# A change to a kernel

A Trainium2 kernel in raw Bass. Each change is traced through the code before it is run; then its result is given, and at the end why.

## The inputs

From the reference program:

~~~python
kernel_name = 'mk_perceiver_d2_seqx_r2_4e9af7'
~~~

The reference program's inputs, by name, type and shape:

~~~text
x: float32 [2, 128, 512]
ctx_1024: float32 [2, 2048, 512]
mask_Bx1xSxS2_ff0: float32 [2, 1, 128, 2048]
L0_xattn_cos: float32 [2048, 32]
L0_xattn_sin: float32 [2048, 32]
L0_xattn_ln_lat_g: float32 [512]
L0_xattn_ln_lat_b: float32 [512]
L0_xattn_ln_ctx_g: float32 [512]
L0_xattn_ln_ctx_b: float32 [512]
L0_xattn_Wq: float32 [512, 1024]
L0_xattn_Wkv: float32 [512, 2048]
L0_xattn_Wo: float32 [1024, 512]
L0_xattn_bo: float32 [512]
L0_attn_wq: float32 [512, 512]
L0_attn_bq: float32 [512]
L0_attn_wk: float32 [512, 512]
L0_attn_bk: float32 [512]
L0_attn_wv: float32 [512, 512]
L0_attn_bv: float32 [512]
L0_attn_wp: float32 [512, 512]
L0_attn_bp: float32 [512]
L0_ffn_weight: float32 [512, 512]
L1_xattn_wo_w: float32 [512, 512]
L1_xattn_wo_b: float32 [512]
L1_attn_query_mat: float32 [512, 16, 64]
L1_attn_key_mat: float32 [512, 16, 64]
L1_attn_value_mat: float32 [512, 16, 64]
L1_attn_linear_m1: float32 [1024, 512]
L1_ffn_W1: float32 [8, 512, 2048]
L1_ffn_b1: float32 [8, 2048]
L1_ffn_W2: float32 [8, 2048, 512]
L1_ffn_b2: float32 [8, 512]
L1_ffn_Wr: float32 [512, 8]
L1_ffn_br: float32 [8]
~~~

## The kernel

This version passes the check below. Parts that the changes do not touch are left out, as marked.

~~~python
from contextlib import ExitStack
import concourse.bass as bass
from concourse import mybir
F32 = mybir.dt.float32
F32R = mybir.dt.float32r
ACT = mybir.ActivationFunctionType
ALU = mybir.AluOpType
AX = mybir.AxisListType
P = 128
NB = 2
D = 512
KD = D // P
# ... lines 13 to 20 left out
NQ = 4
# ... lines 22 to 38 left out
def program(nc, I, out):
    top = ExitStack()
    with top:
# ... lines 42 to 63 left out
        def place(name, shape, kb, dt=F32):
            return nc.alloc_sbuf_tensor_at(name, shape, dt, offset=floor + int(kb * 1024))
# ... lines 66 to 81 left out
        with nc.Block() as block:
            @block.sync
            def _(sp):
                for b in range(NB):
                    sp.dma_start(resid[:, b, :], I["x"][b]).then_inc(consts_in, 16)
                sp.dma_start(ident[:], I["ident"]).then_inc(consts_in, 16)
            @block.vector
            def _(dve):
                dve.memset(ones_row[:], 1.0).then_inc(ones_set, 1)
        cross_attention_rotary(nc, I, locals())
        behind_cross_attention(nc, I, locals())
        stored = sem("stored")
        with nc.Block() as block:
            @block.sync
            def _(sp):
                for b in range(NB):
                    sp.dma_start(out[b], resid[:, b, :]).then_inc(stored, 16)
                sp.wait_ge(stored, 16 * NB)
def behind_cross_attention(nc, I, env):
    sem = env["sem"]
    place = env["place"]
    env["x1_k"] = place("x1_k", [P, 2, S], 141)
    env["x1_mask"] = place("x1_mask", [P, NB, S], 157)
    env["x1_val"] = place("x1_val", [P, 2, NCH, P], 173)
    env["sa1_wq"], env["sa1_wk"] = (place(f"sa1_{n}", [P, KD, 1024], kb) for n, kb in (("wq", 0), ("wk", 16)))
    env["sa1_wv"], env["sa1_wp"] = place("sa1_wv", [P, KD, 1024], 141), place("sa1_wp", [P, 8, D], 157)
    env["sa1_wp_in"] = sem("sa1_wp_in")
    env["w1_raw"], env["w2_raw"] = place("w1_raw", [P, 2, KD, 512], 32), place("w2_raw", [P, 2, 4, D], 48)
    env["w1_in"], env["w2_in"] = ([sem(f"{n}_in{r}") for r in range(2)] for n in ("w1", "w2"))
    env["mo_b2"] = place("mo_b2", [E_MOE, D], 138.5)
    latents(nc, I, env)
def cross_attention_rotary(nc, I, env):
    sem, sb_in, ps_in = env["sem"], env["sb_in"], env["ps_in"]
    resid, ident, ones_row = env["resid"], env["ident"], env["ones_row"]
    normed, normed_T, norm_both = env["normed"], env["normed_T"], env["norm_both"]
    consts_in = env["consts_in"]
    ln_stats, ln_mv, ln_var, ln_std, ln_rstd = (env["ln_" + n] for n in ("stats", "mv", "var", "std", "rstd"))
    ln_s = env["ln_sem"]
    NC = NB * 4
    NT = NC * NQ
    QT = 2 * TOK
    with ExitStack() as st:
# ... lines 124 to 130 stand in the diff
        s = {n: sem("x0_" + n) for n in names}
        s_wq, s_wk = ([s[f"{n}_in{i}"] for i in range(2)] for n in ("wq", "wk"))
        place = env["place"]
        NWB = 7
        wv_raw = place("wv_raw", [P, NWB, 2, 512], 0)
# ... lines 136 to 141 stand in the diff
        slabs = sb_in(st, "slabs", [P, 88 * 256 + (env["floor"] - env["base"]) // 4])
        ctx_hi = sb_in(st, "ctx_hi", [P, 2, KD, 512], F32R)
        ctx_lo = sb_in(st, "ctx_lo", [P, 2, KD, 512], F32R)
        ctx_raw = sb_in(st, "ctx_raw", [P, 4, D])
        tabs = sb_in(st, "tabs", [P, 2, 512])
        vals = sb_in(st, "vals", [P, 4, H * DH0])
        q_T = sb_in(st, "q_T", [P, NQ, 2, TOK])
        turned = sb_in(st, "turned", [P, 2, 2, 512])
        part = sb_in(st, "part", [P, 2, 512])
        prob = sb_in(st, "prob", [P, 2, 4, 512])
        attn_first = sb_in(st, "attn_T0", [P, 8, P])
        ones = sb_in(st, "ones_col", [P, DH0])
        vecs = sb_in(st, "vecs", [P, 4 * KD])
        lat_g, lat_b = vecs[:, 0:KD], vecs[:, KD:2 * KD]
        ctx_g, ctx_b = vecs[:, 2 * KD:3 * KD], vecs[:, 3 * KD:4 * KD]
        cst = sb_in(st, "cst", [P, 4, 6])
        cmv = sb_in(st, "cmv", [P, 2, 4, 2])
        cva = sb_in(st, "cva", [P, 4])
        csd = sb_in(st, "csd", [P, 4])
        crs = sb_in(st, "crs", [P, 2, 4])
        xst = sb_in(st, "xst", [P, NB, 6])
        xmv = sb_in(st, "xmv", [P, NB, 2])
        xva = sb_in(st, "xva", [P, NB])
        xsd = sb_in(st, "xsd", [P, NB])
        xrs = sb_in(st, "xrs", [P, NB])
        wq = vals[:].rearrange("p c n -> p (c n)").rearrange("p (g k n) -> p g k n", g=NQ, k=KD)
        summed = norm_both[:].rearrange("p a n -> p (a n)").rearrange("p (h t) -> p h t", h=H)
        attn = attn_first[:], ctx_raw[:, 0:2, :].rearrange("p a d -> p (a d)").rearrange("p (k t) -> p k t", k=8)
        den = q_T[:].rearrange("p g a t -> p (g a) t")[:, :, 0:P]
        bo = env["causal"]
        a_of = {"A11": (0, 0, 0), "A12": (0, 1, 0), "A22": (0, 1, 1),
                "S2": (1, 0, 0), "S4": (1, 1, 0), "S3": (1, 0, 1), "S1": (1, 1, 1)}
        w_of = {"B11": 0, "T1": 1, "T2": 2, "T3": 3, "T4": 4, "B21": 5, "B22": 6}
        NWD = 5
        full = {n: ctx_full[:, 2 * kh:2 * kh + 2, 256 * th:256 * th + 256]
                for n, kh, th in (("A11", 0, 0), ("A12", 1, 0), ("A21", 0, 1), ("A22", 1, 1))}
        k_ps = ps_in(st, "k_ps", [P, 2, 512])
        u_ps = ps_in(st, "u_ps", [P, 4, 512])
        o_ps = ps_in(st, "o_ps", [P, 2, 512])
        block = st.enter_context(nc.Block())
        @block.sync
        def _(sp):
            def load_ctx(n):
                if n >= 1:
                    sp.wait_ge(s["ctp"], 4 * n)
                sp.dma_start(ctx_raw[:], I["ctx_rows"][n * 512:(n + 1) * 512, :]
                             .rearrange("(c p) d -> p c d", p=P)).then_inc(s["ctx_in"], 16)
            def load_tab(n):
                if n >= 1:
                    sp.wait_ge(s["rope"], 24 * n)
                c = n % 4
                sp.dma_start(tabs[:], I["rot_tabs"][c * P:(c + 1) * P, :]
                             .rearrange("p (a n) -> p a n", a=2)).then_inc(s["tab_in"], 16)
            def load_wq(g):
                sp.dma_start(wq[:, g, :, :], I["wq_rows"][g * P:(g + 1) * P, :]
                             .rearrange("p (k n) -> p k n", k=KD)).then_inc(s_wq[g // 2], 16)
            def load_wv(i, to):
                sp.dma_start(wv_raw[:, to, :, :], I["wv_rows"][i * P:(i + 1) * P, :]
                             .rearrange("p (k n) -> p k n", k=2)).then_inc(s["wv_in"], 16)
            def load_wk(t):
# ... lines 202 to 209 stand in the diff
                load_wq(g)
            load_wk(0)
            load_wk(1)
            load_tab(0)
            for i, to in ((0, "B11"), (2, "T3"), (3, "B22"), (1, "B21")):
                load_wv(i, w_of[to])
            load_ctx(1)
# ... lines 217 to 228 stand in the diff
            sp.wait_ge(s["bo_added"], NB)
            sp.dma_start(env["causal"][:], I["causal4"]).then_inc(env["small_in"], 16)
            sp.wait_ge(s["v_mm"], 2 * NWB * NC)
            sp.dma_start(wo[:], rows4("wo0")).then_inc(s["wo_in"], 16)
            for n, w in env["sa0_w"].items():
                sp.dma_start(w[:], rows4("sa0_" + n)).then_inc(env["sa0_w_in"], 16)
            sp.wait_ge(s["k_mm"], 2 * NT)
            for n in ("sa0_bias", "sa0_bp", "sa0_bv", "sa0_rc", "sa0_rs"):
                sp.dma_start(env[n][:], I[n]).then_inc(env["sa0_w_in"], 16)
            sp.dma_start(env["sgn_w"][:], rows4("sgn_w")).then_inc(env["sa0_w_in"], 16)
        def stats(dve, n):
            dve.wait_ge(s["ctx_in"], 16 * (n + 1))
            for c in range(4):
                dve.bn_stats(cst[:, c, :], ctx_raw[:, c, :]).then_inc(s["c_step"], 1)
        def spread(dve, n):
            dve.wait_ge(s["c_step"], 13 * n + 4)
            for c in range(4):
                dve.bn_aggr(cmv[:, n % 2, c, :], cst[:, c, :]).then_inc(s["c_step"], 1)
            dve.wait_ge(s["c_step"], 13 * n + 8)
            dve.tensor_scalar(cva[:], cmv[:, n % 2, :, 1], EPS, None, ALU.add).then_inc(s["c_var"], 1)
        def center(dve, n):
            dve.wait_ge(s["c_std"], n + 1)
            dve.reciprocal(crs[:, n % 2, :], csd[:]).then_inc(s["c_step"], 1)
            dve.wait_ge(s["c_step"], 13 * n + 9)
            for c in range(4):
                dve.tensor_scalar(ctx_raw[:, c, :], ctx_raw[:, c, :], cmv[:, n % 2, c, 0:1],
                                  crs[:, n % 2, c:c + 1], ALU.subtract, ALU.mult).then_inc(s["c_step"], 1)
        def root(act, n):
            act.wait_ge(s["c_var"], n + 1)
            act.activation(csd[:], cva[:], ACT.Sqrt).then_inc(s["c_std"], 1)
        @block.vector
        def _(dve):
            def low_v(j):
                dve.wait_ge(s["part_hi"], j + 3 if j else 1)
                dve.wait_ge(s["prepared"], (2, 3, 5, 5, 5)[j])
                dve.tensor_tensor(wv_lo[:, j, :, :], wv_raw[:, j, :, :], wv_hi[:, j, :, :],
                                  ALU.subtract).then_inc(s["part_lo"], 1)
            def low_k(t):
                dve.wait_ge(s["wk_hi"], t + 1)
                dve.tensor_tensor(wk_lo[:, t % 2, :, :], wk_raw[:, t % 2, :, :], wk_hi[:, t % 2, :, :],
                                  ALU.subtract).then_inc(s["wk_lo"], 1)
            def sums(n):
                dve.wait_ge(s["csplit"], 4 * n + 4)
                for m, (dst, a, b, op) in enumerate((("A22", "A21", "A22", ALU.add), ("A21", "A11", "A21", ALU.subtract),
                                                     ("A11", "A22", "A11", ALU.subtract),
                                                     ("A12", "A12", "A11", ALU.subtract))):
                    if m:
                        dve.wait_ge(s["part_sum"], 4 * n + m)
                    dve.tensor_tensor(full[dst], full[a], full[b], op).then_inc(s["part_sum"], 1)
            def low_s(n):
                for u in range(2):
                    dve.wait_ge(s["part_hi"], NWB + 2 * n + u + 1)
                    ks = slice(2 * u, 2 * u + 2)
                    dve.tensor_tensor(s_lo[:, ks, :], ctx_full[:, ks, :], s_hi[:, ks, :],
                                      ALU.subtract).then_inc(s["part_lo"], 1)
            def add_products(n, ip):
# ... lines 285 to 287 left out
                dve.wait_ge(s["v_kept"], 2 * v + 1)
                dve.wait_ge(s["v_mm"], NWB * v + 2)
                dve.tensor_tensor(c12, u_ps[:, 1, :], c11, ALU.add).then_inc(s["v_sum"], 1)
                dve.wait_ge(s["v_mm"], NWB * v + 3)
                dve.wait_ge(s["v_sum"], 5 * v + 1)
                dve.tensor_tensor(c22, u_ps[:, 2, :], c12, ALU.add).then_inc(s["v_sum"], 1)
                dve.wait_ge(s["v_mm"], NWB * v + 4)
                dve.wait_ge(s["v_sum"], 5 * v + 2)
                dve.tensor_tensor(c22, u_ps[:, 3, :], c22, ALU.add).then_inc(s["v_sum"], 1)
                dve.wait_ge(s["v_mm"], NWB * v + 6)
                dve.tensor_tensor(c21, u_ps[:, 2, :], c12, ALU.add).then_inc(s["v_sum"], 1)
                dve.wait_ge(s["v_mm"], NWB * v + 7)
                dve.tensor_tensor(c12, u_ps[:, 3, :], c12, ALU.add).then_inc(s["v_sum"], 1)
# ... lines 301 to 308 left out
                dve.tensor_tensor(turned[:, r, 0, :], k_ps[:, 0, :], cos, ALU.mult).then_inc(s["rope"], 1)
                dve.tensor_tensor(turned[:, r, 1, :], k_ps[:, 0, :], sin, ALU.mult).then_inc(s["rope"], 1)
            def turn_second(t):
                r = t % 2
                cos, sin = tabs[:, 0, :], tabs[:, 1, :]
                dve.wait_ge(s["k_mm"], 2 * t + 2)
                if t >= 1:
                    dve.wait_ge(s["rope"], 6 * t)
                dve.tensor_tensor(part[:, 0, :], k_ps[:, 1, :], sin, ALU.mult).then_inc(s["rope"], 1)
                dve.tensor_tensor(part[:, 1, :], k_ps[:, 1, :], cos, ALU.mult).then_inc(s["rope"], 1)
                dve.wait_ge(s["rope"], 6 * t + 3)
                dve.tensor_tensor(turned[:, r, 0, :], turned[:, r, 0, :], part[:, 0, :],
                                  ALU.subtract).then_inc(s["rope"], 1)
                dve.wait_ge(s["rope"], 6 * t + 4)
                dve.tensor_tensor(turned[:, r, 1, :], turned[:, r, 1, :], part[:, 1, :],
                                  ALU.add).then_inc(s["rope"], 1)
            def clip(t):
                for i in range(4):
                    dve.wait_ge(s["exped"], 4 * t + i + 1)
                    dve.tensor_scalar(prob[:, t % 2, i, :], prob[:, t % 2, i, :], LO_CLIP, HI_CLIP,
                                      ALU.max, ALU.min).then_inc(s["clipped"], 1)
            def add(b):
                dve.wait_ge(s["y"], b + 1)
                dve.wait_ge(s["bo_added"], b + 1)
                dve.tensor_tensor(resid[:, b, :], k_ps[:, b, :], resid[:, b, :], ALU.add).then_inc(s["added"], 1)
            dve.memset(ones[:], 1.0).then_inc(env["ones_set"], 1)
            dve.wait_ge(consts_in, 48)
            step = Chain(dve, s["x_step"])
            for b in range(NB):
                step(dve.bn_stats(xst[:, b, :], resid[:, b, :]))
            for b in range(NB):
                step(dve.bn_aggr(xmv[:, b, :], xst[:, b, :]))
            dve.tensor_scalar(xva[:], xmv[:, :, 1], 1.0 + EPS, EPS * EPS, ALU.mult, ALU.add).then_inc(s["x_var"], 1)
            dve.wait_ge(s["x_std"], 1)
            step(dve.reciprocal(xrs[:], xsd[:]))
            for b in range(NB):
                dve.tensor_scalar(normed[:, b, :], resid[:, b, :], xmv[:, b, 0:1], xrs[:, b:b + 1],
                                  ALU.subtract, ALU.mult).then_inc(s["x_ln"], 1)
            stats(dve, 0)
# ... lines 348 to 380 stand in the diff
                    dve.wait_ge(s["bo_in"], 16)
                    for b in range(NB):
                        dve.tensor_tensor(resid[:, b, :], resid[:, b, :], bo[:], ALU.add).then_inc(s["bo_added"], 1)
                if t == 18:
                    dve.wait_ge(s["den_out"], 2)
                    for u in range(2):
                        half = den[:, 4 * u:4 * u + 4, :]
                        dve.reciprocal(half, half).then_inc(s["recip"], 1)
                if t == 19:
                    for u in range(2):
                        dve.wait_ge(s["recip"], u + 1)
                        dve.wait_ge(s["o_out"], u + 1)
                        half = attn[0][:, 4 * u:4 * u + 4, :]
                        dve.tensor_tensor(half, half, den[:, 4 * u:4 * u + 4, :], ALU.mult).then_inc(s["normalised"], 1)
            for k in range(8):
                if k % 4 == 0:
                    dve.wait_ge(s["weighed"], NT - 2 if k == 0 else NT)
                cols = slice((k % 4) * P, (k % 4) * P + P)
                dve.wait_ge(s["den_mm"], 2 + k // 4 + 1)
                dve.reciprocal(den[:, k, :], u_ps[:, 2 + k // 4, cols]).then_inc(s["recip"], 1)
                dve.wait_ge(s["recip"], 2 + k + 1)
                dve.tensor_tensor(attn[1][:, k, :], o_ps[:, k // 4, cols], den[:, k, :],
                                  ALU.mult).then_inc(s["normalised"], 1)
                if k == 4:
                    add(0)
                    dve.wait_ge(s["added"], 1)
                    dve.bn_stats(ln_stats[:, 0, :], resid[:, 0, :]).then_inc(ln_s["ln_step"], 1)
                elif k == 5:
                    dve.wait_ge(ln_s["ln_step"], 1)
                    dve.bn_aggr(ln_mv[:, 0, :], ln_stats[:, 0, :]).then_inc(ln_s["ln_step"], 1)
                    dve.wait_ge(ln_s["ln_step"], 2)
                    dve.tensor_scalar(ln_var[:, 0:1], ln_mv[:, 0, 1:2], EPS, None, ALU.add).then_inc(ln_s["var"], 1)
            dve.wait_ge(ln_s["std"], 1)
            dve.reciprocal(ln_rstd[:, 0:1], ln_std[:, 0:1]).then_inc(ln_s["ln_step"], 1)
            dve.wait_ge(ln_s["ln_step"], 3)
            dve.tensor_scalar(normed[:, 0, :], resid[:, 0, :], ln_mv[:, 0, 0:1], ln_rstd[:, 0:1],
                              ALU.subtract, ALU.mult).then_inc(ln_s["ln"], 1)
            add(1)
        @block.scalar
        def _(act):
# ... lines 421 to 426 left out
            def high_k(t):
                act.wait_ge(s_wk[t % 2], 16 * (t // 2 + 1))
                if t >= 2:
                    act.wait_ge(s["k_mm"], 2 * (t - 1))
                act.activation(wk_hi[:, t % 2, :, :], wk_raw[:, t % 2, :, :], ACT.Copy).then_inc(s["wk_hi"], 1)
# ... lines 432 to 436 left out
            def context(n, k, bank):
                i = 4 * n + k
                act.wait_ge(s["ctp"], i + 1)
                if n >= 1:
                    act.wait_ge(s["v_mm"], 2 * NWB * n)
                if n >= 2:
                    act.wait_ge(s["k_mm"], 8 * (n - 1))
                for dst in (ctx_full[:, k, :], ctx_hi[:, n % 2, k, :]):
                    ins = act.activation(dst, u_ps[:, bank, :], ACT.Identity, bias=ctx_b[:, k:k + 1],
                                         scale=ctx_g[:, k:k + 1])
                ins.then_inc(s["cfull"], 1)
            def queries(g):
                act.wait_ge(s["q_mm"], g + 1)
                act.activation(q_T[:, g, :, :], k_ps[:, g % 2, :].rearrange("p (a t) -> p a t", a=2), ACT.Copy,
                               scale=0.125).then_inc(s["q_out"], 1)
            def keep_products(n, ip):
                v = 2 * n + ip
                c11 = vals[:, ip, 0:512]
                act.wait_ge(s["v_mm"], NWB * v + 1)
                if n >= 1:
                    act.wait_ge(s["weighed"], 4 * n)
                act.activation(c11, u_ps[:, 0, :], ACT.Copy).then_inc(s["v_kept"], 1)
                act.wait_ge(s["v_sum"], 5 * v + 1)
                act.wait_ge(s["v_mm"], NWB * v + 5)
                act.activation(c11, u_ps[:, 0, :], ACT.Copy).then_inc(s["v_kept"], 1)
            def exponent(t):
                for i in range(4):
                    act.wait_ge(s["score"], 4 * t + i + 1)
                    if t >= 2:
                        act.wait_ge(s["weighed"], t - 1)
                        act.wait_ge(s["summed"], 4 * (t - 1))
                    act.activation(prob[:, t % 2, i, :], u_ps[:, i, :], ACT.Exp).then_inc(s["exped"], 1)
            act.wait_ge(s["x_var"], 1)
            act.activation(xsd[:], xva[:], ACT.Sqrt).then_inc(s["x_std"], 1)
            act.wait_ge(s["vecs_in"], 16)
            for k in range(KD):
                act.wait_ge(s["xT"], k // 2 + 1)
                act.activation(normed_T[:, k, :], k_ps[:, k // 2, (k % 2) * TOK:(k % 2 + 1) * TOK], ACT.Identity,
                               bias=lat_b[:, k:k + 1], scale=lat_g[:, k:k + 1]).then_inc(s["xT_out"], 1)
            root(act, 0)
            queries(0)
            for k in range(KD):
                context(0, k, k)
# ... lines 480 to 489 stand in the diff
                    for k in range(KD):
# ... lines 491 to 497 stand in the diff
                        high_v(w)
                if t < NT and r == 0:
                    high_s(n)
                if t == 18:
                    for u in range(2):
                        act.wait_ge(s["weighed"], 16)
                        act.activation(attn[0][:, 4 * u:4 * u + 4, :],
                                       o_ps[:, u, :].rearrange("p (a t) -> p a t", a=4),
                                       ACT.Copy).then_inc(s["o_out"], 1)
                    for u in range(2):
                        act.wait_ge(s["den_mm"], u + 1)
                        act.activation(den[:, 4 * u:4 * u + 4, :], u_ps[:, 2 + u, :].rearrange("p (a t) -> p a t", a=4),
                                       ACT.Copy).then_inc(s["den_out"], 1)
                if t < NT and r == 2:
                    keep_products(n, 1)
                if t >= 1:
                    exponent(t - 1)
                if t < NT and r == 1:
                    keep_products(n, 0)
            act.wait_ge(ln_s["var"], 1)
            act.activation(ln_std[:, 0:1], ln_var[:, 0:1], ACT.Sqrt).then_inc(ln_s["std"], 1)
            act.wait_ge(ln_s["T"], 1)
            act.activation(normed_T[:, :, 0:P], u_ps[:, 0, :].rearrange("p (k t) -> p k t", k=KD),
                           ACT.Copy).then_inc(ln_s["T_out"], 1)
        @block.gpsimd
        def _(pool):
            def split(n, k):
                i = 4 * n + k
                pool.wait_ge(s["cfull"], i + 1)
                pool.tensor_tensor(ctx_lo[:, n % 2, k, :], ctx_full[:, k, :], ctx_hi[:, n % 2, k, :],
                                   ALU.subtract).then_inc(s["csplit"], 1)
            def add_up(t):
                n, g = t // 4, t % 4
                to = summed[:, 4 * g:4 * g + 4, :]
                pool.wait_ge(s["clipped"], 4 * t + 4)
                if t == 16:
                    pool.wait_ge(s["den_mm"], 2)
                for j in range(4 if t < NT - 1 else 2):
# ... lines 536 to 561 left out
            for t in range(NT + 1):
                n, r = t // 4, t % 4
                ahead = t < NT and n + 1 < NC
# ... lines 565 to 586 left out
        def _(pe):
# ... lines 588 to 596 left out
            def queries(g):
                pe.wait_ge(s_wq[g // 2], 32)
                if g < 2:
                    pe.wait_ge(s["xT_out"], KD)
                else:
                    pe.wait_ge(s["q_out"], g - 1)
                for a in range(2):
                    for k in range(KD):
                        ins = pe.matmul(k_ps[:, g % 2, a * TOK:(a + 1) * TOK], wq[:, g, k, a * P:(a + 1) * P],
                                        normed_T[:, k, :], start=(k == 0), stop=(k == KD - 1))
                ins.then_inc(s["q_mm"], 1)
            def product(n, ip, a, w, bank, start, stop):
                src, kh, th = a_of[a]
                rows = slice(256 * th + ip * P, 256 * th + ip * P + P)
                for kk in range(2):
                    k = 2 * kh + kk
                    hi, lo = ((ctx_hi[:, n % 2, k, rows], ctx_lo[:, n % 2, k, rows]),
                              (s_hi[:, k, rows], s_lo[:, k, rows]))[src]
                    for part_a, part_b in ((hi, wv_hi), (hi, wv_lo), (lo, wv_hi)):
                        ins = pe.matmul(u_ps[:, bank, :], part_a, part_b[:, w_of[w], kk, :],
                                        start=(start and kk == 0 and part_a is hi and part_b is wv_hi),
                                        stop=(stop and kk == 1 and part_a is lo), skip_group_check=True)
                ins.then_inc(s["v_mm"], 1)
            def values(n, ip):
                v = 2 * n + ip
                if ip == 1:
                    pe.wait_ge(s["v_sum"], 5 * v)
                    pe.wait_ge(s["v_kept"], 2 * v)
                for bank, (a, w) in enumerate((("A11", "B11"), ("S2", "T2"), ("S3", "T3"), ("S1", "T1"))):
                    if ip == 0:
                        pe.wait_ge(s["exped"], 16 * n + bank + 1)
                    if n == 0 and ip == 0:
                        pe.wait_ge(s["part_lo"], (1, 3, 4, 4)[bank])
                    if bank == 1:
                        pe.wait_ge(s["part_lo"], NWD + 2 * n + 2)
                    if v == 9 and bank >= 2:
                        pe.wait_ge(s["den_out"], bank - 1)
                    product(n, ip, a, w, bank, True, True)
                pe.wait_ge(s["v_kept"], 2 * v + 1)
                pe.wait_ge(s["prepared"], 7)
                product(n, ip, "A12", "B21", 0, False, True)
                pe.wait_ge(s["v_sum"], 5 * v + 2)
                product(n, ip, "A22", "T4", 2, False, True)
                pe.wait_ge(s["v_sum"], 5 * v + 3)
                product(n, ip, "S4", "B22", 3, False, True)
# ... lines 642 to 648 stand in the diff
                        pe.wait_ge(s["q_out"], 4)
                if t >= 1:
                    pe.wait_ge(s["rope"], 6 * (t - 1) + 2 * a + 2)
                for k in range(KD):
                    ins = split_matmul(pe, k_ps[:, a, :], wk_hi[:, t % 2, k, a * P:(a + 1) * P],
                                       wk_lo[:, t % 2, k, a * P:(a + 1) * P], ctx_hi[:, n % 2, k, :],
                                       ctx_lo[:, n % 2, k, :], k == 0, k == KD - 1)
                ins.then_inc(s["k_mm"], 1)
            def scores(t):
                n, g = t // 4, t % 4
                b = n // 4
                pe.wait_ge(s["rope"], 6 * t + 6)
                if t == 0:
                    pe.wait_ge(s["cfull"], KD)
                else:
                    pe.wait_ge(s["exped"], 4 * t)
                if t % 4 == 1:
                    pe.wait_ge(s["v_sum"], 10 * (n + 1))
                    pe.wait_ge(s["v_kept"], 4 * (n + 1))
                if t % 4 == 2 and n + 1 < NC:
                    pe.wait_ge(s["cfull"], 4 * (n + 1) + 4)
                for j in range(4):
                    cols = slice(j * P, (j + 1) * P)
                    for a in range(2):
                        for i in range(4):
                            rows = slice(32 * i, 32 * i + 32)
                            ins = pe.matmul(u_ps[:, i, cols], turned[rows, t % 2, a, cols],
                                            q_T[rows, g, a, b * P:(b + 1) * P], start=(a == 0), stop=(a == 1))
                            if j == 3 and a == 1:
                                ins.then_inc(s["score"], 1)
            def weigh(t):
                n, g = t // 4, t % 4
                c = n % 4
                pe.wait_ge(s["clipped"], 4 * t + 4)
                if g == 0:
                    pe.wait_ge(s["v_sum"], 10 * (n + 1))
                    pe.wait_ge(s["v_kept"], 4 * (n + 1))
                if t == 16:
# ... lines 687 to 696 left out
            def denominators(b):
                by_pair = summed.rearrange("p (a r) t -> p a r t", r=2)
                for u in range(2):
                    pe.wait_ge(s["summed"], 64 if b == 0 else 4 * (NT - 2) if u == 0 else 4 * (NT - 1) + 2)
# ... lines 701 to 704 left out
                    if rest:
                        for j in (2, 3):
                            for i in range(4):
                                r, col = i % 2, (2 + i // 2) * P
                                ins = pe.matmul(u_ps[64 * r:64 * r + 64, 3, col:col + P], ones[:],
                                                prob[:, (NT - 1) % 2, i, j * P:(j + 1) * P], start=False,
# ... lines 711 to 730 left out
            queries(0)
            for k in range(KD):
                transposes(0, k, k)
            queries(1)
            queries(2)
            queries(3)
            for t in range(NT + 1):
                n, r = t // 4, t % 4
                if t < NT:
                    if r == 3 and n + 1 < NC:
# ... lines 741 to 743 left out
                    if t == 18:
                        pe.wait_ge(s["v_sum"], 5 * 9)
# ... lines 746 to 753 left out
                if t < NT and r == 1:
                    values(n, 0)
            pe.wait_ge(s["rope"], 6 * NT)
# ... lines 757 to 759 left out
            weigh(NT - 1)
            pe.wait_ge(s["exped"], 4 * NT)
# ... lines 762 to 768 left out
def latents(nc, I, env):
    sem, ps_in, place = env["sem"], env["ps_in"], env["place"]
    resid, ident, ones_row, normed, normed_T = (env[n] for n in ("resid", "ident", "ones_row", "normed", "normed_T"))
    ln_stats, ln_mv, ln_var, ln_std, ln_rstd = (env["ln_" + n] for n in ("stats", "mv", "var", "std", "rstd"))
# ... lines 773 to 783 left out
    x = {n: sem("x1_" + n) for n in
         ("score", "gate", "masked", "top", "exped", "pT", "act_out", "dve_out", "pv", "den", "spread",
# ... lines 786 to 801 left out
    wr, br, b1, before = (env["mo_small"][n] for n in ("wr", "br", "b1", "before"))
# ... lines 803 to 812 left out
    with ExitStack() as st:
# ... lines 814 to 882 left out
        def _(sp):
            def load_keys(n):
                if n >= 2:
                    sp.wait_ge(x["score"], 4 * (4 * (n - 2) + 4))
                sp.dma_start(k_raw[:, n % 2, :], I["ctx_T"][n * P:(n + 1) * P, :]).then_inc(s_k[n % 2], 16)
            def load_values(n):
                if n >= 2:
                    sp.wait_ge(x["pv"], 4 * (n - 2) + 4)
                sp.dma_start(val[:, n % 2, :, :], I["ctx_heads"][n * P:(n + 1) * P, :]
                             .rearrange("p (c n) -> p c n", c=NCH)).then_inc(s_v[n % 2], 16)
            rows = lambda n: I[n].rearrange("(k p) n -> p k n", p=P)
            for n in range(2):
                load_keys(n)
                sp.dma_start(mask[:, n, :], I["mask"][n]).then_inc(s_m[n], 16)
# ... lines 897 to 900 left out
            sp.dma_start(wo_row[:], I["wo1_row"]).then_inc(w_in, 16)
            sp.dma_start(env["mo_b2"][:], I["b2"]).then_inc(env["small_in"], 16)
# ... lines 903 to 915 left out
            for U in range(2):
                for raw, name, got in ((env["w1_raw"], "w1", env["w1_in"]), (env["w2_raw"], "w2", env["w2_in"])):
                    sp.dma_start(raw[:, U, :, :], I[name][U * P:(U + 1) * P, :]
                                 .rearrange("p (k n) -> p k n", k=4)).then_inc(got[U], 16)
            def load(e, j):
                U = e * NU + j
                sp.wait_ge(mo["w1_lo"], U - 1)
                sp.dma_start(w1_raw[:, j % 2, :, :], I["w1"][bass.ds(U * P, P), :]
                             .rearrange("p (k n) -> p k n", k=KD)).then_inc(s1[j % 2], 16)
                sp.wait_ge(mo["w2_lo"], U - 1)
                sp.dma_start(w2_raw[:, j % 2, :, :], I["w2"][bass.ds(U * P, P), :]
# ... lines 927 to 934 left out
        def _(pool):
# ... lines 936 to 949 left out
            for b in range(NB):
                for n in (1, 3):
# ... lines 952 to 954 left out
                    part_of = sc1[:, b, n * D:(n + 1) * D].rearrange("p (h t) -> p h t", h=4)
                    pool.tensor_tensor(part_of, part_of, rden1[:, b, 4 * n:4 * n + 4].unsqueeze(2)
                                       .broadcast_to([P, 4, P]), ALU.mult).then_inc(a1["scaled_pool"], 1)
        @block.tensor
        def _(pe):
# ... lines 960 to 1022 left out
            def signs(j, b, ks):
                pe.wait_ge(s["T_out"], j + 1)
                pe.wait_ge(s["signed"], 1)
                for part_of in (sg_hi, sg_lo):
                    if part_of is sg_lo:
                        pe.wait_ge(s["sg_lo"], b + 1)
                    for k in ks:
                        ins = pe.matmul(bk[b][:, 1, :], part_of[b][:, k, :], sgn_r[:, k, :],
                                        start=(k == 0 and part_of is sg_hi), stop=(k == KD - 1 and part_of is sg_lo))
# ... lines 1032 to 1089 left out
            def widen(n):
                pe.wait_ge(x["spread"], n + 1)
# ... lines 1092 to 1323 left out
            with pe.Fori(0, E // 2 - 1) as i:
                for half in range(2):
                    expert(i * 2 + half + 1, 1 - half)
            expert(E - 1, 1, last=True)
        @block.scalar
        def _(act):
# ... lines 1330 to 1358 left out
            def exp(i):
                n, half, a = i // 8, i % 8 // 4, i % 4
                if i % 8 == 0:
                    act.wait_ge(x["top"], n + 1)
                    if n >= 2:
                        act.wait_ge(x["spread"], n - 1)
                cut = x_sc[:, n % 2, a, half * (S // 2):(half + 1) * (S // 2)]
                act.activation(cut, cut, ACT.Exp, bias=x_neg[:, n % 2, a:a + 1],
                               accum_out=x_den[:, n % 2, half, a:a + 1]).then_inc(x["exped"], 1)
# ... lines 1368 to 1397 left out
            def high_norm1(b):
                act.wait_ge(s["T_out"], 7 + b)
                half = slice(b * P, (b + 1) * P)
                act.activation(n_hi[:, :, half], normed_T[:, :, half], ACT.Copy).then_inc(a1["n_hi"], 1)
# ... lines 1402 to 1516 left out
        def _(dve):
# ... lines 1518 to 1608 left out
            def denominators(n):
# ... lines 1610 to 1617 left out
                dve.tensor_copy(x_wide[:, o, :].rearrange("p (a d) -> p a d", a=4),
                                x_rden[:, o, :].unsqueeze(2).broadcast_to([P, 4, DHS])).then_inc(x["spread"], 1)
            def normalise(n):
                b, g = n // 4, n % 4
                half = x_T[:, g, b * P:(b + 1) * P]
                dve.wait_ge(x["wide_out"], n + 1)
                dve.tensor_tensor(half, half, o_ps[:, n % 2, 0:P], ALU.mult).then_inc(x["normed"], 1)
# ... lines 1625 to 1633 left out
            def scaled1(b, n):
                dve.wait_ge(a1["exped"], 16 * b + 4 * n + 4)
                dve.reciprocal(rden1[:, b, 4 * n:4 * n + 4], den1[:, b, 4 * n:4 * n + 4]).then_inc(a1["recip"], 1)
                if n % 2 == 0:
                    dve.wait_ge(a1["recip"], 4 * b + n + 1)
                    part_of = sc1[:, b, n * D:(n + 1) * D].rearrange("p (h t) -> p h t", h=4)
                    dve.tensor_tensor(part_of, part_of, rden1[:, b, 4 * n:4 * n + 4].unsqueeze(2)
# ... lines 1641 to 1651 left out
            def low_norm1(b):
                dve.wait_ge(a1["n_hi"], b + 1)
                half = slice(b * P, (b + 1) * P)
                dve.tensor_tensor(n_lo[:, :, half], normed_T[:, :, half], n_hi[:, :, half],
# ... lines 1656 to 1703 left out
            def low_x(b):
                dve.wait_ge(mo["x_hi"], b + 1)
                part_of = slice(b * P, (b + 1) * P)
                dve.tensor_tensor(x_lo[:, :, part_of], bk[1][:, 2 + b, :].rearrange("p (k t) -> p k t", k=KD),
                                  x_hi[:, :, part_of], ALU.subtract).then_inc(mo["x_lo"], 1)
# ... lines 1709 to 1866 left out
            with dve.Fori(0, E // 2 - 1) as i:
                for half in range(2):
                    e = i * 2 + half
                    for j in range(NU):
                        unit(e + 1, j)
                        if j == 0:
                            combine(e, half)
# ... lines 1874 to 1878 left out
def kernel(**inputs):
# ... lines 1880 to 1890 left out
    wv = x["L0_xattn_Wkv"][:, 1024:].reshape(2, 2, 128, 2, 512).transpose(3, 0, 2, 1, 4).reshape(4 * 128, 1024)
    tab = lambda a: np.tile(a.T.reshape(32, 4, 512).transpose(1, 0, 2), (1, 4, 1)).reshape(4 * 128, 512)
    def twice(row):
        a = np.zeros((128, row.size), np.float32)
        a[0] = a[32] = row
        return a
    theta = 1.0 / np.float32(10000.0) ** (np.float32(2.0) * np.arange(16, dtype=np.float32) / np.float32(32))
    angle = np.arange(128, dtype=np.float32)[:, None] * theta[None, :].astype(np.float32)
    rope = np.cos(angle).astype(np.float32), np.sin(angle).astype(np.float32)
    arrays = {
        "x": x["x"], "ident": np.eye(128, dtype=np.float32), "vecs": vecs, "wq_rows": wq,
        "rot_tabs": np.concatenate([tab(x["L0_xattn_cos"]), tab(x["L0_xattn_sin"])], axis=1),
        "ctx_rows": x["ctx_1024"].reshape(4096, 512),
        "wk_rows": wk, "wv_rows": wv, "wo0": x["L0_xattn_Wo"],
        "bo0": np.tile(x["L0_xattn_bo"], (128, 1)),
        "causal4": np.tile(np.where(np.tril(np.ones((128, 128), bool)), 0, MASKED).astype(np.float32), (1, 4)),
        "sa0_wq": x["L0_attn_wq"].T, "sa0_wk": x["L0_attn_wk"].T, "sa0_wv": x["L0_attn_wv"].T,
        "sa0_wp": x["L0_attn_wp"].T,
        "sa0_bias": twice(np.concatenate([x["L0_attn_bq"], x["L0_attn_bk"]])),
        "sa0_bp": np.tile(x["L0_attn_bp"], (128, 1)), "sa0_bv": x["L0_attn_bv"].reshape(4, 128).T,
        "sa0_rc": np.tile(rope[0], (1, 32)), "sa0_rs": np.tile(rope[1], (1, 32)),
        "sgn_w": x["L0_ffn_weight"].T,
        "mask": x["mask_Bx1xSxS2_ff0"].reshape(2, 128, 2048),
        "ctx_T": x["ctx_1024"].transpose(0, 2, 1).reshape(1024, 2048),
        "ctx_heads": x["ctx_1024"].reshape(2, 16, 128, 4, 128).transpose(0, 3, 2, 1, 4).reshape(1024, 2048),
        "wo1": x["L1_xattn_wo_w"].T, "wo1_row": x["L1_xattn_wo_b"][None],
        "sa1_wq": x["L1_attn_query_mat"].reshape(512, 1024), "sa1_wk": x["L1_attn_key_mat"].reshape(512, 1024),
        "sa1_wv": x["L1_attn_value_mat"].reshape(512, 1024), "sa1_wp": x["L1_attn_linear_m1"],
        "w1": x["L1_ffn_W1"].reshape(8, 4, 128, 4, 512).transpose(0, 3, 2, 1, 4).reshape(4096, 2048),
        "w2": x["L1_ffn_W2"].reshape(8, 4, 4, 128, 512).transpose(0, 1, 3, 2, 4).reshape(4096, 2048),
        "b1": x["L1_ffn_b1"].reshape(128, 128).T, "b2": x["L1_ffn_b2"],
        "wr": x["L1_ffn_Wr"].reshape(4, 128, 8).transpose(1, 0, 2), "br": x["L1_ffn_br"][None],
        "before": np.tile(np.tril(np.ones((8, 8), np.float32), -1).reshape(1, 64), (128, 1)),
    }
    nc = bacc.Bacc("TRN2", target_bir_lowering=False, num_devices=1)
    aps, named = {}, {}
    for name, a in arrays.items():
        a = np.ascontiguousarray(a)
# ... lines 1929 to 1934 stand in the diff
~~~

## The check

Each version is built for the chip and then run in the instruction-level simulator with its race detector on. The run must end, and the outputs must be finite and agree with the reference within bounds. A version can fail by a data race, a semaphore race, a deadlock, NaN or inf, wrong values, a read of memory that it has not written, or a refusal by the build. The simulator fills memory that was never written with NaN and refuses most reads of bytes that still belong to an earlier tile.

## Change 1, to the kernel above

~~~diff
--- before.py
+++ after.py
@@ -124,7 +124,7 @@
         names = ("vecs_in", "wq_in0", "wq_in1", "ctx_in", "tab_in", "wv_in", "wk_in0", "wk_in1", "wo_in",
                  "x_step", "x_var", "x_std", "x_ln", "xT", "xT_out", "q_mm", "q_out",
                  "c_step", "c_var", "c_std", "ctp", "cfull", "csplit", "part_sum", "part_hi", "part_lo",
-                 "wk_hi", "wk_lo", "v_mm", "v_kept", "v_sum",
+                 "wk_hi", "wk_lo", "wk_kept", "v_mm", "v_kept", "v_sum",
                  "k_mm", "rope", "score", "exped", "clipped",
                  "summed", "weighed", "o_out", "den_mm", "den_out", "recip", "normalised", "y", "added", "bo_in",
                  "bo_added", "rounded", "prepared")
@@ -136,6 +136,7 @@
         wv_lo, wv_hi = (place(n, [P, NWB, 2, 512], kb, F32R) for n, kb in (("wv_lo", 0), ("wv_hi", 28)))
         wk_raw = place("wk_raw", [P, 2, KD, 256], 56)
         wk_lo, wk_hi = (place(n, [P, 2, KD, 256], kb, F32R) for n, kb in (("wk_lo", 56), ("wk_hi", 64)))
+        wk_bits = place("wk_bits", [P, 2, KD, 256], 64)
         ctx_full = place("ctx_full", [P, KD, 512], 72)
         s_lo, s_hi = (place(n, [P, KD, 512], kb, F32R) for n, kb in (("s_lo", 72), ("s_hi", 80)))
         wo = place("x0_wo", [P, 8, D], 72)
@@ -202,8 +203,19 @@
                 g = t % 4
                 if t >= 2:
                     sp.wait_ge(s["k_mm"], 2 * (t - 1))
-                sp.dma_start(wk_raw[:, t % 2, :, :], I["wk_rows"][g * P:(g + 1) * P, :]
-                             .rearrange("p (k n) -> p k n", k=KD)).then_inc(s_wk[t % 2], 16)
+                    sp.wait_ge(s["wk_kept"], 32 * min(t - 1, 4))
+                if t < 4:
+                    sp.dma_start(wk_raw[:, t % 2, :, :], I["wk_rows"][g * P:(g + 1) * P, :]
+                                 .rearrange("p (k n) -> p k n", k=KD)).then_inc(s_wk[t % 2], 16)
+                    return
+                for half, part_of in ((0, wk_bits), (1024, wk_raw)):
+                    sp.dma_start(part_of[:, t % 2, :, :], I["wk_parts"][g * P:(g + 1) * P, half:half + 1024]
+                                 .rearrange("p (k n) -> p k n", k=KD)).then_inc(s_wk[t % 2], 16)
+            def keep_wk(t):
+                sp.wait_ge(s["wk_lo"], t + 1)
+                for half, part_of in ((0, wk_bits), (1024, wk_raw)):
+                    sp.dma_start(I["wk_parts"][t * P:(t + 1) * P, half:half + 1024].rearrange("p (k n) -> p k n", k=KD),
+                                 part_of[:, t % 2, :, :]).then_inc(s["wk_kept"], 16)
             sp.dma_start(vecs[:], I["vecs"]).then_inc(s["vecs_in"], 16)
             load_ctx(0)
             for g in range(NQ):
@@ -217,12 +229,16 @@
             sp.dma_start(bo[:], I["bo0"]).then_inc(s["bo_in"], 16)
             for name, t_in in env["mo_small"].items():
                 sp.dma_start(t_in[:], I[name]).then_inc(env["small_in"], 16)
+            keep_wk(0)
+            keep_wk(1)
             for t in range(1, NT):
                 n, r = t // 4, t % 4
+                if r == 0:
+                    load_tab(n)
                 if t + 1 < NT:
                     load_wk(t + 1)
-                if r == 0:
-                    load_tab(n)
+                if t < 3:
+                    keep_wk(t + 1)
                 if r == 3 and n + 2 < NC:
                     load_ctx(n + 2)
             rows4 = lambda n: I[n].rearrange("(k p) n -> p k n", p=P)
@@ -348,33 +364,34 @@
             spread(dve, 0)
             center(dve, 0)
             low_k(0)
+            low_k(1)
             for t in range(NT + 1):
                 n, r = t // 4, t % 4
                 if t < NT:
-                    if r == 0:
-                        sums(n)
+                    if t in (1, 2):
+                        low_k(t + 1)
                     if r == 2 and n + 1 < NC:
                         center(dve, n + 1)
-                    if t + 1 < NT:
-                        low_k(t + 1)
                     turn_first(t)
                     if r == 2:
                         add_products(n, 1)
                     turn_second(t)
-                    if r == 3 and n + 2 < NC:
-                        stats(dve, n + 2)
+                    if t == 0:
+                        sums(0)
+                    if r == 3 and n + 1 < NC:
+                        sums(n + 1)
+                    if r == 0:
+                        if t == 0:
+                            for j in range(NWD):
+                                low_v(j)
+                        low_s(n)
+                        if n + 1 < NC:
+                            stats(dve, n + 1)
                 if t >= 1:
                     clip(t - 1)
                 if t < NT:
-                    if t == 0:
-                        for j in range(NWD):
-                            low_v(j)
-                    if r == 0:
-                        low_s(n)
-                        if t == 0:
-                            stats(dve, 1)
-                        if n + 1 < NC:
-                            spread(dve, n + 1)
+                    if r == 0 and n + 1 < NC:
+                        spread(dve, n + 1)
                     if r == 1:
                         add_products(n, 0)
                 if t == 11:
@@ -480,10 +497,11 @@
             queries(1)
             high_k(0)
             queries(2)
+            high_k(1)
             high_v("B11")
             high_v("B21")
+            queries(3)
             high_v("B22")
-            queries(3)
             for t in range(NT + 1):
                 n, r = t // 4, t % 4
                 if t < NT and r == 3 and n + 1 < NC:
@@ -491,7 +509,7 @@
                         context(n + 1, k, k)
                 if t < NT and r == 2 and n + 1 < NC:
                     root(act, n + 1)
-                if t + 1 < NT:
+                if t in (1, 2):
                     high_k(t + 1)
                 if t == 0:
                     for w in ("T1", "T2", "T3", "T4"):
@@ -642,7 +660,10 @@
             def project(t, a):
                 n = t // 4
                 if a == 0:
-                    pe.wait_ge(s["wk_lo"], t + 1)
+                    if t < 4:
+                        pe.wait_ge(s["wk_lo"], t + 1)
+                    else:
+                        pe.wait_ge(s_wk[t % 2], 32 * (t // 2))
                     if t % 4 == 0:
                         pe.wait_ge(s["csplit"], 4 * n + 4)
                     if t == 0:
@@ -1929,6 +1950,7 @@
         named["in_" + name] = a
         aps[name] = nc.dram_tensor("in_" + name, a.shape, mybir.dt.from_np(a.dtype), kind="ExternalInput").ap()
     out = nc.dram_tensor("out_x", (2, 128, 512), F32, kind="ExternalOutput").ap()
+    aps["wk_parts"] = nc.dram_tensor("wk_parts", (4 * 128, 2048), F32, kind="Internal").ap()
     program(nc, aps, out)
     r = run_bass_kernel_spmd(nc, [named], core_ids=[0])
     return r.results[0]["out_x"]
~~~

### Trace

1. Hunks in order.
 - Names: a new semaphore `wk_kept`.
 - Buffers: `wk_bits`, F32, 64 KiB offset, the same bytes as `wk_hi`.
 - `load_wk`: for t>=2 an extra wait on `wk_kept`; for t>=4 two loads from DRAM `wk_parts` into `wk_bits` and `wk_raw`. New `keep_wk(t)` stores both halves of slot t%2.
 - Sync stream: `keep_wk(0)`, `keep_wk(1)` before the loop, `keep_wk(2)`, `keep_wk(3)` inside it; `load_tab` moves ahead of `load_wk`.
 - Vector stream: `low_k` runs for t=0..3 only; `sums`, `low_v`, `low_s`, `stats`, `spread` are reordered.
 - Scalar stream: `high_k(1)` is earlier, `high_k` stops at 3, `queries(3)` moves before `high_v("B22")`.
 - Tensor stream: `project` waits `wk_lo` for t<4, otherwise `s_wk[t % 2]` at `32 * (t // 2)`.
 - Host: internal DRAM tensor `wk_parts` [512, 2048] F32.

2. Shapes and bytes. `wk_bits` is 2*4*256*4 = 8 KiB at 64..72, exactly `wk_hi`. `wk_raw` and `wk_lo` share 56..64. One slot is 4 KiB per partition, 1024 floats, which matches `half:half + 1024`. No SBUF growth. The DMAs are F32 to F32 without a cast, so issuing them from sync is legal. The stored bits are the already split F32R values, so reloading them gives the matmul the same bits. Closed.

3. Does the load count on `s_wk` fit? Slot 0: t=0 gives 16, t=2 gives 32, t=4 adds 32 for 64, t=6 gives 96. `project(4)` waits 32*2=64 and `project(6)` 96. Slot 1: t=1 16, t=3 32, t=5 64, t=7 96; `project(5)` waits 64. Last t=31: 32*15=480; issued 32 + 14*32 = 480. Each is the full total for the slot at that time, since `load_wk(t+2)` waits `k_mm >= 2 * (t + 1)`, after `project(t)`. `high_k(2)` and `high_k(3)` wait 32, also full. Closed.

4. Do overwrites of slots wait for the matmuls? `load_wk(4)` waits `k_mm >= 6`, so `project(2)` is finished with both parts of slot 0. `high_k(2)` waits `k_mm >= 2` before writing `wk_hi` slot 0, and it also follows `load_wk(2)` through `s_wk[0] >= 32`. The matmul side closes.

5. Are the stores finished before their sources are overwritten? `keep_wk(t)` waits `s["wk_lo"] >= t + 1`; `wk_lo` t comes after `wk_hi` t, so both halves are written. Each call issues two DMAs with `.then_inc(s["wk_kept"], 16)`, 32 in all.
 Sync stream by hand:
 - `keep_wk(0)`: wait `wk_lo >= 1`, two stores from slot 0.
 - `keep_wk(1)`: wait `wk_lo >= 2`, two stores from slot 1. Nothing here waits for `wk_kept`.
 - t=1, `load_wk(2)`: wait `k_mm >= 2`, then `wk_kept >= 32 * min(1, 4)` = 32, then write `wk_raw` slot 0.
 At that wait 64 increments are outstanding from four stores. Is 32 necessarily the 32 of `keep_wk(0)`?

6. The Trainium skill's DMA page states that a DMA's +16 is made of separate engine completions, that completion is not FIFO per issuing engine, and that two DMAs in flight sharing one semaphore can satisfy a wait before the first has landed. So 32 may be made up partly of `keep_wk(1)` increments while a store of `keep_wk(0)` still reads `wk_raw[:, 0]`. Does another wait order them? `k_mm >= 2` comes from the matmuls of `project(0)`, which wait `wk_lo >= 1` and never wait on a store. `wk_lo >= 2` comes from the vector engine, also not from a store. Nothing orders the two keeps. The wait is ambiguous.

7. Further trips. t=1 goes on to `keep_wk(2)` (total 96), then t=2 `load_wk(3)` waits 32*2=64. Then `keep_wk(3)` brings the total to 128, and t=3 `load_wk(4)` waits 96. `load_wk(5)` onward waits 128, the full total, and is clean. The wait for 32 is therefore ambiguous.

8. How do other shared semaphores behave in this kernel? `consts_in` is waited at 48, all three loads. `s_wq[g // 2]` is waited at 32 for both loads of a pair, even for g=0. `load_ctx(n)` waits `ctp >= 4 * n`, so the earlier load has finished. Those keep the total unambiguous; `wk_kept` does not, so the printed code gives it no similar protection.

9. Is there a deadlock before this? Sync blocks in `keep_wk(1)` until `low_k(1)`. That needs `high_k(1)`, after `queries(2)` on scalar, which needs `q_mm >= 3`; tensor `queries(2)` waits `q_out >= 1`, supplied by `queries(0)`. `load_wk(1)` and the weight loads were issued before the keeps. `load_ctx(1)` waits `ctp >= 4`, from the tensor work on context 0. No cycle there. At t=4 `load_tab(1)` waits `rope >= 24`, work of t=3, which needs weights already loaded; `load_wk(5)` behind it is not needed by t=3. Closed.

10. Vector reorder. At t=0 `turn_first(0)` needs `k_mm >= 1`, whose `project(0)` needs `csplit >= 4` and `wk_lo >= 1`; `sums(0)` is not needed for either. `low_v(1)` needs `part_hi >= 4`: B11, B21, B22, T1, all issued by scalar without `sums` or clip. `low_s(0)` follows `sums(0)`, as `high_s` would need. `stats(1)` needs `ctx_in >= 32`, and the `c_step` sequence stays stats, spread, center per n, 13 each. At t=3 `sums(1)` waits `csplit >= 8` ahead of `clip(2)`; whether gpsimd performs its splits before any wait on `clip(2)` stands in left-out lines. That point stays open and is not used. It occurs later than `load_wk(2)`.

11. Weighing. The addressing, the loads' counts and the bit aliasing hold. The fault met first is `sp.wait_ge(s["wk_kept"], 32 * min(t - 1, 4))` in `load_wk(2)`, with both keeps issued without a wait between them: different increments can meet 32. It stands regardless of how the actual timing falls. The forecast is a semaphore race on `wk_kept`, with a data race as the second candidate.

Verdict before the run: it fails with a semaphore race (chance of passing: 10 in 100).

### Result

The version read memory that it had not written, or went out of bounds.

~~~text
RuntimeError: Attempt to read data for sbuf tensor wk_bits_93 (id: 42) accessed memory that's potentially conflicting with
  - wk_hi_92 (line 65, 
~~~

## Trying a fix

The message refuses a read through `wk_bits`, whose bytes conflict with `wk_hi`; the rest of it is cut. `wk_bits` and `wk_hi` both stand at 64 KiB. `high_k(0)` writes the slot as `wk_hi`, and `keep_wk(0)` then reads it as `wk_bits`. The change added both that tensor and that read. The same slip stands in three more places: the second store reads `wk_raw` after `low_k` wrote `wk_lo`, and from `load_wk(4)` on the matmuls read `wk_hi` and `wk_lo` after loads through `wk_bits` and `wk_raw`. A repair has to move the parts through the tensors that the engines use, viewed as F32 so that the sync queue does not cast. The ambiguous count of step 6 needs a wait for every store issued so far: 64, 96, 128.

~~~diff
--- before.py
+++ after.py
@@ -137,5 +137,4 @@
         wk_raw = place("wk_raw", [P, 2, KD, 256], 56)
         wk_lo, wk_hi = (place(n, [P, 2, KD, 256], kb, F32R) for n, kb in (("wk_lo", 56), ("wk_hi", 64)))
-        wk_bits = place("wk_bits", [P, 2, KD, 256], 64)
         ctx_full = place("ctx_full", [P, KD, 512], 72)
         s_lo, s_hi = (place(n, [P, KD, 512], kb, F32R) for n, kb in (("s_lo", 72), ("s_hi", 80)))
@@ -204,17 +203,17 @@
                 if t >= 2:
                     sp.wait_ge(s["k_mm"], 2 * (t - 1))
-                    sp.wait_ge(s["wk_kept"], 32 * min(t - 1, 4))
+                    sp.wait_ge(s["wk_kept"], 32 * min(t, 4))
                 if t < 4:
                     sp.dma_start(wk_raw[:, t % 2, :, :], I["wk_rows"][g * P:(g + 1) * P, :]
                                  .rearrange("p (k n) -> p k n", k=KD)).then_inc(s_wk[t % 2], 16)
                     return
-                for half, part_of in ((0, wk_bits), (1024, wk_raw)):
-                    sp.dma_start(part_of[:, t % 2, :, :], I["wk_parts"][g * P:(g + 1) * P, half:half + 1024]
+                for half, part_of in ((0, wk_hi), (1024, wk_lo)):
+                    sp.dma_start(part_of[:, t % 2, :, :].bitcast(F32), I["wk_parts"][g * P:(g + 1) * P, half:half + 1024]
                                  .rearrange("p (k n) -> p k n", k=KD)).then_inc(s_wk[t % 2], 16)
             def keep_wk(t):
                 sp.wait_ge(s["wk_lo"], t + 1)
-                for half, part_of in ((0, wk_bits), (1024, wk_raw)):
+                for half, part_of in ((0, wk_hi), (1024, wk_lo)):
                     sp.dma_start(I["wk_parts"][t * P:(t + 1) * P, half:half + 1024].rearrange("p (k n) -> p k n", k=KD),
-                                 part_of[:, t % 2, :, :]).then_inc(s["wk_kept"], 16)
+                                 part_of[:, t % 2, :, :].bitcast(F32)).then_inc(s["wk_kept"], 16)
             sp.dma_start(vecs[:], I["vecs"]).then_inc(s["vecs_in"], 16)
             load_ctx(0)
~~~

Each read of a slot now goes through the tensor that last wrote it, and every wait on `wk_kept` asks for all that was issued: 64 before `load_wk(2)`, 96 before `load_wk(3)`, 128 from `load_wk(4)` on. No semaphore is added beyond the change's own. The main risk is that the build refuses an F32 write into a tensor that feeds F32R matmuls. The early `sums(n + 1)` still rests on left-out Pool lines. Chance of passing: 62 in 100.

The patched version passed the check.

The run confirms the shared handles and the F32 views, which the build accepted, and the early `sums(n + 1)` met no deadlock; it was not run on a chip. For the refused read, only the handle changes. The new counts cure the separate ambiguity of step 6. But "needs a wait for every store issued so far" is false for 96: the earlier wait for 64 already covers `keep_wk(1)`, so `load_wk(3)` gives up overlap with the stores of `keep_wk(2)`.

## Why change 1 failed

The check's own rule decides the case: most reads through a placed tensor are refused where the bytes were last written through another that overlaps it. Before the change the K weights had no store and no reload of their split parts. The DMA wrote `wk_raw` and both engines read it under that name; `wk_hi` and `wk_lo` were each written by an engine and read under their own names.

A second fault stood behind it: a wait on a shared count must not be reachable by increments of DMAs that it does not mean, unless those are ordered after the wait or after the increments that it counts. At the wait for 32, which means the stores of `keep_wk(0)`, the increments of `keep_wk(1)` were ordered after neither.

By the code's offsets a chip would fetch the same, already written bytes, ordered by the `wk_lo` wait, so on the refused read only the checker objects.

The trace in hindsight. Step 2 went wrong. It noted that `wk_bits` is "exactly `wk_hi`" and closed with the stored bits being "the already split F32R values", as if equal bytes sufficed; step 11 repeated that the bit aliasing holds. The stated check refuses most reads of bytes that still belong to an earlier tile, and a list of who writes `wk_bits` before `keep_wk(0)` comes out empty.

Steps 5 to 7 recount correctly, and the DMA page's warning about a shared semaphore applies. That is a second fault, not the one reported. The refused read comes earlier, in `keep_wk`, so step 11 was also wrong to call the wait in `load_wk(2)` "the fault met first".

To carry over. When a change adds a second placed tensor over existing bytes, or moves a read to an overlapping one, list for each read the last write to its bytes, and check that this write went through the same tensor. Matching offsets and a correct wait do not satisfy this checker.
